# A change to a kernel

A Trainium2 kernel in raw Bass. Each change is traced through the code before it is run; then its result is given, and at the end why.

## The inputs

The reference program's inputs, by name, type and shape:

~~~text
x: float32 [16, 128, 512]
ctx_2048: float32 [16, 128, 512]
L0_xattn_w: float32 [512]
L0_xattn_u: float32 [512]
L0_ffn_gate_w: float32 [8, 512]
L0_ffn_expert_gate_w: float32 [8, 256, 512]
L0_ffn_expert_up_w: float32 [8, 256, 512]
L0_ffn_expert_down_w: float32 [8, 512, 256]
L0_ffn_shared_gate_w: float32 [1024, 512]
L0_ffn_shared_up_w: float32 [1024, 512]
L0_ffn_shared_down_w: float32 [512, 1024]
L0_ffn_shared_expert_gate_w: float32 [1, 512]
~~~

## The kernel

This version passes the check below. Parts that the changes do not touch are left out, as marked.

~~~python
from contextlib import ExitStack
import concourse.bass as bass
from concourse import mybir
F32, F16, I32, U32 = mybir.dt.float32, mybir.dt.float16, mybir.dt.int32, mybir.dt.uint32
ALU, ACT, AX = mybir.AluOpType, mybir.ActivationFunctionType, mybir.AxisListType
ds = bass.ds
P = 128
B, T, H = 16, 128, 512
E, IE, IS, TOPK = 8, 256, 1024, 2
HC = H // P
IC = IE // P
SU = IS // IE
NSLOT = (TOPK * B * T + E * (P - 1)) // P
GUW, DW = HC * 2 * IE, IC * H
UW = GUW + DW
LAG = 2
NX = LAG + 1
NB = 6
SPLIT0 = 1
XS = 1024.0
EPS = 1e-5
RN = E + 1
SHARED, ROUTER = E, E + 1
S_GU, S_D, TANH, KAPPA, YINV = range(5)
HI_LO = [(0, 0), (0, 1), (1, 0)]
WKV0 = E * UW
SH0 = WKV0 + 4 * 2 * H
N_EXP = SU * B
GATHERS = 4
PADS = B * T
LISTS = E * B
XW = H + E
TOP_STEPS, GATE_STEPS, NORM_STEPS, SCALE_STEPS = 5, 1, 4, 10
CONSTS, WKVC = 17, 6
LIST_STEPS, ZEROS, PROBS = 5, 5, 4
def wait_from(eng, sem, value):
    if not (isinstance(value, int) and value <= 0):
        eng.wait_ge(sem, value)
def span(ap, start, n):
    return ap[:, start:start + n] if isinstance(start, int) else ap[:, ds(start, n)]
def rows(dram, t):
    return dram[t * P:(t + 1) * P, :] if isinstance(t, int) else dram[ds(t * P, P), :]
def turns(eng, turn):
    for i in range(SPLIT0):
        turn(i)
    turn(SPLIT0, shared_split=True)
    turn(LAG, j=0, se=0)
    turn(LAG + 1, j=1, se=1, he=0)
    with eng.Fori(LAG + 2, LAG + E - 1) as i:
        turn(i, j=i - LAG, se=i - LAG, he=i - (LAG + 1), le=i - (LAG + 2))
    turn(LAG + E - 1, j=E - 1, he=E - 2, le=E - 3)
    turn(LAG + E, j=E, le=E - 2)
    with eng.Fori(LAG + E + 1, B - 2) as i:
        turn(i, j=i - LAG)
    turn(B - 2, j=B - 2 - LAG)
    turn(B - 1, j=B - 1 - LAG)
class Link:
    def __init__(self, eng, sem):
        self.eng, self.sem, self.n = eng, sem, 0
    def __call__(self, ins):
        self.n += 1
        ins.then_inc(self.sem, 1)
        self.eng.wait_ge(self.sem, self.n)
def build(nc, x, ctx_t, wu, wr, wgu, wd, out):
    ctx = ExitStack()
    with ctx:
        def sb(name, shape, dt=F32):
            return ctx.enter_context(nc.sbuf_tensor(name, shape, dt))
        def bank(name):
            return ctx.enter_context(nc.psum_tensor(name, [P, 512], F32))
        def sems(names):
            return [ctx.enter_context(nc.semaphore(n)) for n in names.split()]
        xn_dram = nc.dram_tensor("xn_rows", (B * T + P, XW), F32).ap()
        ids_dram = nc.dram_tensor("lists", ((LISTS + 1) * P, 1), I32).ap()
        ids_tiles = ids_dram.rearrange("(r p) a -> r (p a)", p=P)
        wall = sb("wall", [P, SH0 + SU * UW])
        wall16 = wall[:, :].bitcast(F16)
        xt = sb("xt", [P, NX * 2 * H], F16)
# ... lines 79 to 100 left out
        posi, toki, listi = sb("posi", [P, TOPK], I32), sb("toki", [P, 1], I32), sb("listi", [P, 1], I32)
        eidi, idsi, wsl = sb("eidi", [P, NSLOT], I32), sb("idsi", [P, NSLOT], I32), sb("wsl", [P, NSLOT])
        idx = [sb(f"idx{i}", [P, 1], I32) for i in range(GATHERS)]
        adx = [sb(f"adx{i}", [P, 1], I32) for i in range(2)]
        iota8, iotaj, iotap = sb("iota8", [P, E]), sb("iotaj", [P, NSLOT]), sb("iotap", [P, 1])
        half_y = sb("half_y", [P, 1])
        def taken(n, at=[0]):
            at[0] += n
            return cb[:, at[0] - n:at[0]]
        r_d, r_sum, r_inv = taken(B * E), taken(B), taken(B)
        r_cnt, r_tiles, r_end, r_off = taken(E).bitcast(I32), taken(E), taken(E), taken(E)
        r_cmp, r_eid, r_row, r_one, r_of = taken(NSLOT * E), taken(NSLOT), taken(E), taken(E), taken(2)
        ids_back, ids_float = yb[0:NSLOT, 0:P].bitcast(I32), yb[0:NSLOT, P:2 * P]
        late = [(B - NB + k) % NB for k in range(NB)]
        xg = [xb[:, k * XW:(k + 1) * XW] for k in late[0:GATHERS]]
        ye = [xb[:, k * XW:k * XW + H] for k in late[GATHERS:]]
        xe = [kb[:, :].bitcast(F16), xnb[:, :].bitcast(F16)]
        KT, YT, XT, LG = bank("KT"), bank("YT"), bank("XT"), bank("LG")
        GU = [bank("GU0"), bank("GU1")]
        HT, DN = bank("HT"), bank("DN")
        small_ld, x_ld, c_ld, e_ld = sems("small_ld x_ld c_ld e_ld")
        sh_ld, sh_lo = sems("sh_ld0 sh_ld1 sh_ld2 sh_ld3"), sems("sh_lo0 sh_lo1 sh_lo2 sh_lo3")
        xn_st, out_st, added = sems("xn_st out_st added")
        consts, tables, tables_act = sems("consts tables tables_act")
        stat1, agg1, norm1, k_rdy, k_t, kp1, exps, v1, v2 = sems(
            "stat1 agg1 norm1 k_rdy k_t kp1 exps v1 v2")
        scans, nd, rcp, ymul, y_rdy, y_t, x1_rdy, stat2, agg2, norm2 = sems(
            "scans nd rcp ymul y_rdy y_t x1_rdy stat2 agg2 norm2")
        xn_rdy, xn_t, x_hi, x_lo, logits, lg_rdy, gate_tanh, top, gated = sems(
            "xn_rdy xn_t x_hi x_lo logits lg_rdy gate_tanh top gated")
        gu, tanh, a1, h_rdy, h_t, h_hi, h_lo, dn, dn_free = sems("gu tanh a1 h_rdy h_t h_hi h_lo dn dn_free")
        sq, sq_sum, sq_red, exponents, scale_step, w_hi, w_ws, w_lo = sems(
            "sq sq_sum sq_red exponents scale_step w_hi w_ws w_lo")
        token, masked, ranked, listed, probs_st, weighed, rt, rt_exp, rt_pos, ids_zero, ids_zst, scattered, ids_ld, ids_f, ids_t, ids_rdy = sems(
            "token masked ranked listed probs_st weighed rt rt_exp rt_pos ids_zero ids_zst scattered ids_ld ids_f ids_t ids_rdy")
        gather = sems("gather0 gather1 gather2 gather3")
        idx_rdy, adx_rdy, g_t, g_hi, g_lo, wr_lo, half_rdy, waited = sems(
            "idx_rdy adx_rdy g_t g_hi g_lo wr_lo half_rdy waited")
        def wkv(t, r, n=1):
            if isinstance(t, int):
                return wall[:, WKV0 + ((t % 2) * 4 + r) * H:WKV0 + ((t % 2) * 4 + r + n) * H]
            return wall[:, ds((t % 2) * (4 * H) + (WKV0 + r * H), n * H)]
        def wkv_chunk(t, r, c):
            off = WKV0 + r * H + c * T
            if isinstance(t, int):
                return wall[:, (t % 2) * 4 * H + off:(t % 2) * 4 * H + off + T]
            return wall[:, ds((t % 2) * (4 * H) + off, T)]
        def part(buf, t):
            return buf[:, (t % 2) * H:(t % 2 + 1) * H] if isinstance(t, int) else buf[:, ds((t % 2) * H, H)]
        def xrow(t):
            return span(xb, (t % NB) * XW, H)
        def xt_row(t, lo):
            return span(xt, (t % NX) * (2 * H) + lo * H, H)
        def split(base, off, n):
            return wall16[:, 2 * base + off:2 * base + off + n] if isinstance(base, int) \
                else wall16[:, ds(base * 2 + off, n)]
        def gate_up(base, lo, c, n=1):
            return split(base, lo * GUW + c * 2 * IE, n * 2 * IE)
        def down(base, lo, c, n=1):
            return split(base, 2 * GUW + lo * DW + c * H, n * H)
        def scale(row, k):
            return span(scl, row * 5 + k, 1)
        def sh_base(s):
            return SH0 + s * UW
        def plain(eng):
            eng.sem_inc(waited, 1)
        block = ctx.enter_context(nc.Block())
        @block.sync
        def _(sp):
            def load_x(t):
                wait_from(sp, out_st, (t - (NB - 1)) * 16)
                plain(sp)
                wait_from(sp, x_ld, t * 16)
                plain(sp)
                sp.dma_start(xrow(t), rows(x, t)).then_inc(x_ld, 16)
            def load_ctx(t):
                wait_from(sp, y_rdy, t - 1)
                plain(sp)
                wait_from(sp, c_ld, t * 16)
                plain(sp)
                sp.dma_start(part(cb, t), rows(ctx_t, t)).then_inc(c_ld, 16)
            def store_xn(t):
                sp.wait_ge(xn_rdy, t + 1)
                plain(sp)
                sp.dma_start(rows(xn_dram, t)[:, 0:H], xnb[:]).then_inc(xn_st, 16)
            def store_sum(j):
                sp.wait_ge(dn_free, j + 1)
                plain(sp)
                wait_from(sp, out_st, j * 16)
                plain(sp)
                sp.dma_start(rows(out, j), xrow(j)).then_inc(out_st, 16)
# ... lines 192 to 205 left out
            load_ctx(0)
            sp.wait_ge(ids_zero, 2)
            sp.dma_start(ids_tiles[0:LISTS, :], xnb[:, 0:P].bitcast(I32)).then_inc(ids_zst, 16)
            sp.dma_start(ids_tiles[LISTS:LISTS + 1, :], xnb[0:1, 0:P].bitcast(I32)).then_inc(ids_zst, 16)
            sp.dma_start(xn_dram[PADS:PADS + P, 0:H], yb[:]).then_inc(ids_zst, 16)
            sp.dma_start(xn_dram[PADS:PADS + P, H:XW], yb[:, 0:E]).then_inc(ids_zst, 16)
            sp.dma_start(out[PADS:PADS + P, :], yb[:]).then_inc(ids_zst, 16)
            for s in range(SU):
                sp.dma_start(span(wall, (4 + s) * UW, GUW), wgu[E + s]).then_inc(sh_ld[s], 16)
# ... lines 215 to 220 left out
            load_expert(1)
            def turn(i, j=None, se=None, he=None, le=None, shared_split=False):
                is_first, is_last = isinstance(i, int) and i == 0, isinstance(i, int) and i == B - 1
                if not is_first and not is_last:
                    load_ctx(i + 1)
                if se is not None and not (isinstance(se, int) and se < 2):
                    load_expert(se)
                if not is_first:
                    store_xn(i - 1)
                if j is not None and not (isinstance(j, int) and j == 0):
                    store_sum(j - 1)
                if not (isinstance(i, int) and (i == 0 or i >= B - 2)):
                    load_x(i + 2)
            turns(sp, turn)
            store_xn(B - 1)
            sp.wait_ge(y_rdy, B)
            load_expert(E - 1)
            store_sum(B - LAG - 1)
            sp.wait_ge(rt, PROBS)
            sp.dma_start(xn_dram[0:PADS, H:XW].rearrange("(t p) e -> p t e", p=P),
                         r_d.rearrange("p (t e) -> p t e", e=E)).then_inc(probs_st, 16)
            for j in range(B - LAG, B - 1):
                store_sum(j)
            store_sum(B - 1)
# ... lines 245 to 247 left out
        def _(pool):
            link = Link(pool, consts)
            pool.memset(yb[:], 0.0).then_inc(ids_zero, 1)
            pool.iota(xnb[:, 0:P].bitcast(I32), [[1, P]], base=PADS, channel_multiplier=0).then_inc(ids_zero, 1)
            for buf in (ssq, ssqe, scf, sci):
                link(pool.memset(buf[:], 0))
# ... lines 254 to 269 left out
            def norm(t, k, stats_rdy, steps, used):
                pool.wait_ge(stats_rdy, t + 1)
                wait_from(pool, used, t)
                plain(pool)
                nc.gpsimd.tensor_scalar(nrm[:, k, 0:1], mv[:, k, 1:2], EPS, None, ALU.add).then_inc(steps, 1)
                nc.gpsimd.tensor_scalar(nrm[:, k, 1:2], mv[:, k, 0:1], -1.0, None, ALU.mult).then_inc(steps, 1)
                pool.wait_ge(steps, t * NORM_STEPS + 2)
                nc.gpsimd.tensor_tensor(nrm[:, k, 2:3], nrm[:, k, 0:1], mhalf[:], ALU.pow).then_inc(steps, 1)
                pool.wait_ge(steps, t * NORM_STEPS + 3)
                nc.gpsimd.tensor_tensor(nrm[:, k, 3:4], nrm[:, k, 1:2], nrm[:, k, 2:3], ALU.mult).then_inc(steps, 1)
            def first_product(t):
                pool.wait_ge(c_ld, t * 16 + 16)
                pool.wait_ge(exps, t + 1)
                nc.gpsimd.tensor_tensor(wkv(t, 1), wkv(t, 0), part(cb, t), ALU.mult).then_inc(v1, 1)
            def second_product(t):
                nc.gpsimd.tensor_tensor(wkv(t, 3), wkv(t, 2), part(cb, t), ALU.mult).then_inc(v2, 1)
            def expert_lo(e, k):
                raw = (e + 1) * UW + k * (GUW // 2)
                hi, lo = (gate_up(e * UW, q, 0, HC) if k < 2 else down(e * UW, q, 0, IC) for q in range(2))
                if k == 0:
                    pool.wait_ge(w_ws, e * 3 + 3)
                if k < 2:
                    half = GUW // 2
                    hi, lo = split(e * UW, k * half, half), split(e * UW, GUW + k * half, half)
                ins = nc.gpsimd.tensor_tensor(lo, span(wall, raw, GUW // 2), hi, ALU.subtract)
                if k == 2:
                    ins.then_inc(w_lo, 1)
            def scales(k, row):
                base = 0 if isinstance(k, int) and k == 0 else k * SCALE_STEPS + 1
                TS, n = nc.gpsimd.tensor_scalar, 0
                def step(ins, wait=True):
                    nonlocal n
                    n += 1
                    ins.then_inc(scale_step, 1)
                    if wait:
                        pool.wait_ge(scale_step, base + n)
                        plain(pool)
                pool.wait_ge(exponents, k * 3 + 3)
                plain(pool)
                field = [scf[:, 4 + f:5 + f] for f in range(5)]
                e_gu, e_d, h_gu, h_d, tmp = (scf[:, c:c + 1] for c in (0, 1, 2, 3, 9))
                step(TS(scf[:, 0:4], sci[:, 0:4], 1.0, None, ALU.mult))
                step(TS(scf[:, 4:6], scf[:, 2:4], -1.0, 205.0, ALU.mult, ALU.add), False)
                step(TS(field[TANH], h_gu, 38.0, None, ALU.add), False)
                step(TS(tmp, h_gu, 2.0, 83.0, ALU.mult, ALU.add), False)
                step(TS(field[YINV], e_gu, -84.0, None, ALU.add))
                step(nc.gpsimd.tensor_tensor(field[KAPPA], tmp, e_gu, ALU.subtract), False)
                step(nc.gpsimd.tensor_tensor(field[YINV], field[YINV], h_d, ALU.add))
                step(TS(field[YINV], field[YINV], 0.0, 254.0, ALU.max, ALU.min))
                step(TS(sci[:, 4:9], scf[:, 4:9], float(1 << 23), None, ALU.mult))
                step(pool.tensor_copy(span(scl, row * 5, 5).bitcast(I32), sci[:, 4:9]))
                assert n == SCALE_STEPS
            norm(0, 0, agg1, norm1, k_rdy)
            def scatter(t):
                if isinstance(t, int) and t == 0:
                    pool.wait_ge(ids_zst, ZEROS * 16)
                else:
                    pool.wait_ge(scattered, t * (TOPK * 16))
                    plain(pool)
                    pool.tensor_scalar(toki[:], toki[:], P, None, ALU.add).then_inc(token, 1)
                    pool.wait_ge(token, t)
                    plain(pool)
                pool.wait_ge(listed, t * LIST_STEPS + LIST_STEPS)
                plain(pool)
                for k in range(TOPK):
                    pool.indirect_dma_start(ids_dram, bass.IndirectOffsetOnAxis(ap=posi[:, k:k + 1], axis=0),
                                            toki[:], None).then_inc(scattered, 16)
            scales(0, ROUTER)
            nc.gpsimd.tensor_scalar(scale(ROUTER, YINV), scale(ROUTER, TANH), 2.0, None,
                                    ALU.mult).then_inc(scale_step, 1)
            def turn(i, j=None, se=None, he=None, le=None, shared_split=False):
                if not (isinstance(i, int) and i == B - 1):
                    norm(i + 1, 0, agg1, norm1, k_rdy)
                first_product(i)
                if not (isinstance(i, int) and i == 0):
                    norm(i - 1, 1, agg2, norm2, xn_rdy)
                second_product(i)
                if le is not None:
                    for k in range(3):
                        expert_lo(le, k)
                if se is not None:
                    scales(se + 2, se)
                if not (isinstance(i, int) and i < 3):
                    scatter(i - 3)
                if shared_split:
                    scales(1, SHARED)
            turns(pool, turn)
            norm(B - 1, 1, agg2, norm2, xn_rdy)
            for t in range(B - 3, B):
                scatter(t)
            scales(E + 1, E - 1)
            pool.wait_ge(scattered, TOPK * B * 16)
            pool.wait_ge(rt_pos, 2)
            pool.indirect_dma_start(ids_back, None, ids_tiles,
                                    bass.IndirectOffsetOnAxis(ap=listi[0:NSLOT, 0:1], axis=0)).then_inc(ids_ld, 16)
            pool.wait_ge(ids_rdy, 1)
            pool.wait_ge(xn_st, 16 * B)
            pool.wait_ge(probs_st, 16)
            pool.wait_ge(out_st, 16 * (B - 2))
            def gather_tile(j, r):
                if not isinstance(j, int):
                    pool.wait_ge(gather[r], (j - r) // GATHERS * 16)
                elif j >= GATHERS:
                    pool.wait_ge(gather[r], j // GATHERS * 16)
                pool.tensor_copy(idx[r][:], span(idsi, j, 1)).then_inc(idx_rdy, 1)
                wait_from(pool, weighed, j - GATHERS + 1)
                plain(pool)
                pool.wait_ge(idx_rdy, j + 1)
                plain(pool)
                pool.indirect_dma_start(xg[r], None, xn_dram, bass.IndirectOffsetOnAxis(ap=idx[r][:, 0:1], axis=0)
                                        ).then_inc(gather[r], 16)
            def add_rows(j, r):
                wait_from(pool, added, j * 16)
                plain(pool)
                pool.tensor_copy(adx[r][:], span(idsi, j, 1)).then_inc(adx_rdy, 1)
                pool.wait_ge(dn_free, j + (B + 1))
                plain(pool)
                pool.wait_ge(adx_rdy, j + 1)
# ... lines 388 to 393 left out
            for j in range(GATHERS + 1, 2 * GATHERS):
                gather_tile(j, j % GATHERS)
                add_rows(j - (GATHERS + 1), (j + 1) % 2)
            with pool.Fori(2, (NSLOT - GATHERS) // GATHERS + 1) as m:
                for r in range(GATHERS):
                    gather_tile(m * GATHERS + r, r)
# ... lines 400 to 406 left out
        def _(act):
            def square(src, junk, n, out1):
                nc.scalar.activation(junk, src, ACT.Square, accum_out=out1).then_inc(sq, 1)
# ... lines 410 to 415 left out
            def first_norm(t):
                act.wait_ge(norm1, (t + 1) * NORM_STEPS)
                wait_from(act, k_t, t)
                plain(act)
                nc.scalar.activation(kb[:], xrow(t), ACT.Identity, bias=nrm[:, 0, 3:4],
                                     scale=nrm[:, 0, 2:3]).then_inc(k_rdy, 1)
            def second_norm(t):
                act.wait_ge(norm2, (t + 1) * NORM_STEPS)
                wait_from(act, xn_t, t)
                wait_from(act, xn_st, 16 * t)
                if isinstance(t, int) and t == 0:
                    act.wait_ge(ids_zst, ZEROS * 16)
                plain(act)
                nc.scalar.activation(xnb[:], xrow(t), ACT.Identity, bias=nrm[:, 1, 3:4],
                                     scale=nrm[:, 1, 2:3]).then_inc(xn_rdy, 1)
            def both_exps(t):
                act.wait_ge(kp1, t + 1)
                wait_from(act, ymul, t - 1)
                plain(act)
                for c in range(HC):
                    nc.scalar.activation(wkv_chunk(t, 2, c), wkv_chunk(t, 1, c), ACT.Exp, bias=wkvc[:, 4, c:c + 1])
                nc.scalar.activation(wkv(t, 0), wkv(t, 1), ACT.Exp).then_inc(exps, 1)
            def act_hi(t):
                act.wait_ge(xn_t, t + 1)
                if not isinstance(t, int) or t >= NX:
                    act.wait_ge(gu, (t - NX + 1) * SU)
                plain(act)
                nc.scalar.activation(xt_row(t, 0), XT[:], ACT.Copy, scale=XS).then_inc(x_hi, 1)
# ... lines 444 to 450 left out
            def unit_tanh(n, par, row):
                act.wait_ge(gu, n + 1)
                wait_from(act, h_rdy, n - 1)
                plain(act)
                nc.scalar.activation(th[par][:], GU[par][:, 0:IE], ACT.Tanh, scale=scale(row, TANH)).then_inc(tanh, 1)
            def unit_hi(n, par):
                act.wait_ge(h_t, n + 1)
                wait_from(act, dn, n - 1)
                nc.scalar.activation(hx[par][:, 0:IE], HT[:, 0:IE], ACT.Copy).then_inc(h_hi, 1)
            def shared_square(s):
                act.wait_ge(sh_ld[s], 32)
                wait_from(act, sq_sum, 1)
                raw = (4 + s) * UW
                square(span(wall, raw, GUW), span(wall, sh_base(s), GUW), GUW, ssq[:, s:s + 1])
                square(span(wall, raw + GUW, DW), span(wall, sh_base(s) + GUW, DW), DW, ssq[:, SU + s:SU + s + 1])
# ... lines 466 to 472 left out
            def expert_square(e, k):
                if k == 0:
                    act.wait_ge(e_ld, (e + 1) * 32)
                    plain(act)
                    act.wait_ge(sq_sum, e + 2)
                act.wait_ge(sq, e * 3 + (2 * SU + 1 + k))
                plain(act)
                n = GUW // 2
                square(span(wall, (e + 1) * UW + k * n, n), junk[:], n, ssqe[:, (0, 2, 1)[k]:(0, 2, 1)[k] + 1])
            def expert_piece(e, k):
                half = GUW // 2
                raw = span(wall, (e + 1) * UW + k % 3 * half, half)
                if k == 0:
                    act.wait_ge(scale_step, e * SCALE_STEPS + (3 * SCALE_STEPS + 1))
                    plain(act)
                    wait_from(act, w_lo, e)
                    plain(act)
                if k < 3:
                    hi = split(e * UW, k * half, half) if k < 2 else down(e * UW, 0, 0, IC)
                    nc.scalar.activation(hi, raw, ACT.Copy, scale=scale(e, S_GU if k < 2 else S_D)).then_inc(w_hi, 1)
                else:
                    act.wait_ge(w_hi, e * 3 + (2 * SU + 2 + k - 3))
                    plain(act)
                    nc.scalar.activation(raw, raw, ACT.Copy, scale=scale(e, S_GU if k < 5 else S_D)).then_inc(w_ws, 1)
            first_norm(0)
            act.wait_ge(scale_step, SCALE_STEPS + 1)
            nc.scalar.activation(wr_hl[:, 0, :], wr_raw[:], ACT.Copy, scale=scale(ROUTER, S_GU)).then_inc(w_hi, 1)
            shared_square(0)
            def turn(i, j=None, se=None, he=None, le=None, shared_split=False):
                is_first, is_last = isinstance(i, int) and i == 0, isinstance(i, int) and i == B - 1
                n = None if j is None else j * SU
                def square_(k):
                    if se is not None:
                        expert_square(se, k)
                def piece(k):
                    if he is not None:
                        expert_piece(he, k)
                both_exps(i)
                if is_first:
                    shared_square(1)
                    shared_square(2)
                if n is not None and not (isinstance(j, int) and j == 0):
                    unit_hi(n - 1, 1)
                square_(0)
                if n is not None:
                    unit_tanh(n, 0, SHARED)
                if not is_first:
                    second_norm(i - 1)
                square_(1)
                if n is not None:
                    unit_hi(n, 0)
                square_(2)
                if n is not None:
                    unit_tanh(n + 1, 1, SHARED)
                if not (isinstance(i, int) and i < 2):
                    router_out(i - 2)
                if not is_first:
                    act_hi(i - 1)
                if not is_last:
                    first_norm(i + 1)
                if n is not None:
                    unit_hi(n + 1, 1)
                    piece(0)
                    unit_tanh(n + 2, 0, SHARED)
                piece(1)
                piece(2)
                if n is not None:
                    unit_hi(n + 2, 0)
                    piece(3)
                    unit_tanh(n + 3, 1, SHARED)
                piece(4)
                piece(5)
                if is_first:
                    shared_square(3)
                if shared_split:
                    for s in range(SU):
                        shared_hi(s)
            turns(act, turn)
            def shared_tile(j, beside=lambda u: None):
                n = SU * j
                unit_hi(n - 1, 1)
                for u in range(SU):
                    unit_tanh(n + u, u % 2, SHARED)
                    beside(u)
                    if u < SU - 1:
                        unit_hi(n + u, u % 2)
            def last_of_mix(u):
                if u == 0:
                    second_norm(B - 1)
                if u == 1:
                    router_out(B - 2)
                    act_hi(B - 1)
                if u == 2:
                    router_out(B - 1)
                if u == 3:
                    expert_square(E - 1, 0)
                    expert_square(E - 1, 1)
            def last_expert(u):
                if u == 1:
                    expert_piece(E - 1, 0)
                if u == 2:
                    expert_piece(E - 1, 1)
                    expert_piece(E - 1, 2)
            shared_tile(B - LAG, last_of_mix)
            act.wait_ge(rt, 1)
            nc.scalar.activation(r_d, r_d, ACT.Exp).then_inc(rt_exp, 1)
            expert_square(E - 1, 2)
            shared_tile(B - LAG + 1, last_expert)
            def gathered_hi(j, r):
                act.wait_ge(g_t, j + 1)
                wait_from(act, gu, N_EXP + j - 1)
                nc.scalar.activation(xe[r][:, 0:H], XT[:], ACT.Copy, scale=XS).then_inc(g_hi, 1)
            def expert_unit(j, r, ahead=True):
                e = act.value_load(span(eidi[0:1, :], j, 1), min_val=0, max_val=E - 1)
                if ahead:
                    gathered_hi(j + 1, 1 - r)
                unit_hi(N_EXP + j - 1, (N_EXP + 1 + r) % 2)
                unit_tanh(N_EXP + j, (N_EXP + r) % 2, e)
            act.wait_ge(rt_pos, 2)
            gathered_hi(0, 0)
            expert_unit(0, 0)
            with act.Fori(0, (NSLOT - 3) // 2) as m:
                expert_unit(m * 2 + 1, 1)
                expert_unit(m * 2 + 2, 0)
            expert_unit(NSLOT - 2, 1)
            expert_unit(NSLOT - 1, 0, ahead=False)
            unit_hi(N_EXP + NSLOT - 1, 0)
        @block.tensor
        def _(pe):
            def transposes(dst, src, n, done):
                for c in range(n):
                    ins = nc.tensor.transpose(dst[:, c * P:(c + 1) * P], src[:, c * P:(c + 1) * P], ident[:])
                ins.then_inc(done, 1)
            def keys_t(t):
                pe.wait_ge(k_rdy, t + 1)
                wait_from(pe, kp1, t)
                transposes(KT, kb, HC, k_t)
            def y_back(t):
                pe.wait_ge(y_rdy, t + 1)
                wait_from(pe, x1_rdy, t)
                transposes(YT, yb, HC, y_t)
            def xn_t_(t):
                pe.wait_ge(xn_rdy, t + 1)
                wait_from(pe, x_lo, t)
                transposes(XT, xnb, HC, xn_t)
# ... lines 618 to 638 left out
            def ranks(t):
                pe.wait_ge(masked, t * 2 + 2)
                pe.wait_ge(lg_rdy, t + 2 if not isinstance(t, int) else min(t + 2, B))
                nc.tensor.matmul(LG[:, 16:16 + E], tri[:], mask[:], start=True, stop=True)
                nc.tensor.matmul(LG[:, 16 + E:16 + 2 * E], ones[:], mask[:], start=True, stop=True).then_inc(ranked, 1)
            def products(par, lhs, base, first, last):
                for m in range(first, last):
# ... lines 646 to 649 left out
            def hidden_t(n, par):
                pe.wait_ge(h_rdy, n + 1)
                wait_from(pe, h_lo, n)
                transposes(HT, hb[par], IC, h_t)
# ... lines 654 to 673 left out
            def shared_down(j, u):
                return sh_base(u), u == 0, u == SU - 1, j
# ... lines 676 to 689 left out
            keys_t(0)
            def turn(i, j=None, se=None, he=None, le=None, shared_split=False):
                is_first, is_last = isinstance(i, int) and i == 0, isinstance(i, int) and i == B - 1
                if j is None:
                    if not is_first:
                        xn_t_(i - 1)
                    keys_t(i + 1)
                    y_back(i)
                    if is_first:
                        sum_squares(1, 2 * SU + 1, 0)
                else:
                    def beside(u):
                        if u == 0:
                            if not (isinstance(i, int) and i < 4):
                                pe.wait_ge(listed, (i - 4) * LIST_STEPS + 2)
                            router(i - 2, E + 1 if se is None else i + (2 - LAG))
                        if u == 1:
                            xn_t_(i - 1)
                        if u == 2 and not (isinstance(i, int) and i < 3):
                            ranks(i - 3)
                        if u == 2 and se is not None:
                            sum_squares(se + 2, se * 3 + (2 * SU + 4), i - 1)
                    shared_units(j, beside)
                    if not is_last:
                        keys_t(i + 1)
                    y_back(i)
            turns(pe, turn)
            def last_of_mix(u):
                if u == 0:
                    pe.wait_ge(listed, (B - 4) * LIST_STEPS + 2)
                    router(B - 2, E + 1)
                if u == 1:
                    xn_t_(B - 1)
                    ranks(B - 3)
                if u == 2:
                    pe.wait_ge(listed, (B - 3) * LIST_STEPS + 2)
                    router(B - 1)
                    ranks(B - 2)
                if u == 3:
                    pe.wait_ge(listed, (B - 2) * LIST_STEPS + 2)
                    ranks(B - 1)
            def last_steps(u):
                if u == 0:
                    pe.wait_ge(listed, (B - 1) * LIST_STEPS + 2)
                    sum_squares(1 + E, 2 * SU + 1 + 3 * E, B)
                if u == 2:
                    pe.wait_ge(ids_f, 1)
                    nc.tensor.transpose(KT[:, 0:NSLOT], ids_float, ident[0:NSLOT, 0:NSLOT]).then_inc(ids_t, 1)
            shared_units(B - LAG, last_of_mix)
            shared_units(B - LAG + 1, last_steps)
            def gathered_t(j, r):
                pe.wait_ge(gather[r], 16 * (j // GATHERS + 1) if isinstance(j, int)
                           else ((j - r) // GATHERS) * 16 + 16)
                wait_from(pe, g_lo, j)
                transposes(XT, xg[r], HC, g_t)
            def expert_of(j):
                return pe.value_load(span(eidi[0:1, :], j, 1), min_val=0, max_val=E - 1) * UW
# ... lines 747 to 755 left out
            pe.wait_ge(w_lo, E)
            pe.wait_ge(rt_pos, 2)
            gathered_t(0, 0)
            for j in range(GATHERS):
                expert_unit(j, j)
            with pe.Fori(1, (NSLOT - GATHERS) // GATHERS + 1) as m:
                for r in range(GATHERS):
                    expert_unit(m * GATHERS + r, r)
# ... lines 764 to 770 left out
        def _(dve):
            TT, STT = nc.vector.tensor_tensor, nc.vector.scalar_tensor_tensor
            def grid(ap):
                return ap.rearrange("p (c t) -> p c t", t=T)
            def keys(t):
                dve.wait_ge(k_t, t + 1)
                wait_from(dve, ymul, t - 1)
                TT(wkv(t, 1), KT[:], growth[:], ALU.subtract).then_inc(kp1, 1)
            def scan_e(t):
                dve.wait_ge(c_ld, t * 16 + 16)
                dve.wait_ge(v1, t + 1)
                nc.vector.tensor_tensor_scan(wkv(t, 0), decay[:], wkv(t, 0), 0.0, ALU.mult, ALU.add).then_inc(scans, 1)
            def scan_ev(t):
                nc.vector.tensor_tensor_scan(wkv(t, 1), decay[:], wkv(t, 1), 0.0, ALU.mult, ALU.add).then_inc(scans, 1)
            def add_now(t):
                dve.wait_ge(scans, t * 2 + 2)
                dve.wait_ge(v2, t + 1)
                now, before = grid(wkv(t, 2, 2))[:, :, 1:T], grid(wkv(t, 0, 2))[:, :, 0:T - 1]
                TT(now, now, before, ALU.add).then_inc(nd, 1)
            def reciprocals(t, first, n):
                if first == 0:
                    dve.wait_ge(nd, t + 1)
                for c in range(first, first + n):
                    a = wkv_chunk(t, 2, c)
                    nc.vector.reciprocal(a, a).then_inc(rcp, 1)
            def quotient(t):
                dve.wait_ge(rcp, t * HC + HC)
                wait_from(dve, y_t, t)
                if isinstance(t, int) and t == 0:
                    dve.wait_ge(ids_zst, ZEROS * 16)
                TT(yb[:], wkv(t, 3), wkv(t, 2), ALU.mult).then_inc(ymul, 1)
                dve.wait_ge(ymul, t + 1)
                nc.vector.tensor_scalar(grid(yb[:])[:, :, 0:1], grid(part(cb, t))[:, :, 0:1], 1.0, None,
                                        ALU.mult).then_inc(y_rdy, 1)
            def read_row(t, k, stat):
                plain(dve)
                nc.vector.bn_stats(st6[:, k, :], xrow(t)).then_inc(stat, 1)
            def mean_var(t, k, stat, agg, used):
                dve.wait_ge(stat, t + 1)
                wait_from(dve, used, t * NORM_STEPS)
                plain(dve)
                nc.vector.bn_aggr(mv[:, k, :], st6[:, k, :]).then_inc(agg, 1)
# ... lines 813 to 825 left out
            def act_lo(t):
                dve.wait_ge(x_hi, t + 1)
                STT(xt_row(t, 1), XT[:], XS, xt_row(t, 0), ALU.mult, ALU.subtract).then_inc(x_lo, 1)
            def small_steps(t=None, l=None, k=None):
                TS, base = nc.vector.tensor_scalar, None if l is None else l * LIST_STEPS
                if t is not None:
                    dve.wait_ge(lg_rdy, t + 1)
                    plain(dve)
                    nc.vector.max(mx8[:], lgt[:, 0:E]).then_inc(top, 1)
                if k is not None:
                    if not isinstance(k, int) or k > 0:
                        dve.wait_ge(scale_step, k * SCALE_STEPS + 1)
                        plain(dve)
                    dve.wait_ge(sq_sum, k + 1)
                    plain(dve)
                    if isinstance(k, int) and k == 1:
                        ins = nc.vector.tensor_reduce(scw[:], LG[:, 0:2 * SU].rearrange("p (a s) -> p a s", s=SU),
                                                      AX.X, ALU.max)
                    else:
                        ins = nc.vector.tensor_copy(scw[:], LG[:, 0:2])
                    ins.then_inc(sq_red, 1)
                if l is not None:
                    dve.wait_ge(ranked, l + 1)
                    TT(pos[:], counts[:], LG[:, 16:16 + E], ALU.add).then_inc(listed, 1)
                if t is not None:
                    dve.wait_ge(top, t * TOP_STEPS + 1)
                    plain(dve)
                    nc.vector.max_index(ix8[:], mx8[:], lgt[:, 0:E]).then_inc(top, 1)
                if k is not None:
                    dve.wait_ge(sq_red, k + 1)
                    TS(sci[:, 0:2], scw[:].bitcast(I32), 23, None, ALU.logical_shift_right).then_inc(exponents, 1)
                if l is not None:
                    dve.wait_ge(listed, base + 1)
                    TT(counts[:], counts[:], LG[:, 16 + E:16 + 2 * E], ALU.add).then_inc(listed, 1)
                    TT(pos2[:], ones2[:], pos[:].unsqueeze(1).to_broadcast([P, TOPK, E]), ALU.mult).then_inc(listed, 1)
                if t is not None:
                    dve.wait_ge(gate_tanh, t + 1)
                    TS(span(gate, t, 1), sg[:], 1.0, half_y[:], ALU.add, ALU.mult).then_inc(gated, 1)
                if k is not None:
                    dve.wait_ge(exponents, k * 3 + 1)
                    TS(sci[:, 2:4], sci[:, 0:2], 1, None, ALU.add).then_inc(exponents, 1)
                if t is not None:
                    TS(span(lga, t * E, E), lgt[:, 0:E], 1.0, None, ALU.mult).then_inc(top, 1)
                    TS(span(mxa, t, 1), mx8[:, 0:1], 1.0, None, ALU.mult).then_inc(top, 1)
                if l is not None:
                    dve.wait_ge(listed, base + 3)
                    nc.vector.tensor_reduce(posf[:], pos2[:], AX.X, ALU.add).then_inc(listed, 1)
                if k is not None:
                    dve.wait_ge(exponents, k * 3 + 2)
                    TS(sci[:, 2:4], sci[:, 2:4], 1, None, ALU.logical_shift_right).then_inc(exponents, 1)
                if t is not None:
                    dve.wait_ge(top, t * TOP_STEPS + 2)
                    wait_from(dve, masked, t * 2)
                    TS(chosen[:], ix8[:, 0:TOPK], 1.0, None, ALU.mult).then_inc(top, 1)
                if l is not None:
                    dve.wait_ge(listed, base + 4)
                    wait_from(dve, scattered, l * (TOPK * 16))
                    TS(posi[:], posf[:], 1.0, None, ALU.mult).then_inc(listed, 1)
            def choices(t):
                dve.wait_ge(top, t * TOP_STEPS + TOP_STEPS)
                wait_from(dve, listed, t * LIST_STEPS)
                TT(ones2[:], iota8[:].unsqueeze(1).to_broadcast([P, TOPK, E]),
                   chosen[:].unsqueeze(2).to_broadcast([P, TOPK, E]), ALU.is_equal).then_inc(masked, 1)
                dve.wait_ge(masked, t * 2 + 1)
                TT(mask[:], ones2[:, 0, :], ones2[:, 1, :], ALU.add).then_inc(masked, 1)
            def shared_lo(s):
                raw, base = (4 + s) * UW, sh_base(s)
# ... lines 893 to 907 left out
            def hidden(n, par, row):
                dve.wait_ge(tanh, n + 1)
                STT(th[par][:], th[par][:], 1.0, GU[par][:, 0:IE], ALU.add, ALU.mult).then_inc(a1, 1)
                dve.wait_ge(a1, n + 1)
                wait_from(dve, h_t, n - 1)
                STT(hb[par][:], th[par][:], scale(row, KAPPA), GU[par][:, IE:2 * IE], ALU.mult,
                    ALU.mult).then_inc(h_rdy, 1)
            def hidden_lo(n, par):
                dve.wait_ge(h_hi, n + 1)
                TT(hx[par][:, IE:2 * IE], HT[:, 0:IE], hx[par][:, 0:IE], ALU.subtract).then_inc(h_lo, 1)
            def accumulate(j):
                dve.wait_ge(gated, j * GATE_STEPS + GATE_STEPS)
                dve.wait_ge(dn, j * SU + SU)
                STT(xrow(j), DN[:], span(gate, j, 1), xrow(j), ALU.mult, ALU.add).then_inc(dn_free, 1)
# ... lines 922 to 928 left out
            link(nc.vector.tensor_scalar(k_[1], k_[0], -1.0, None, ALU.mult))
            link(TT(k_[2], u, k_[1], ALU.max))
            link(TT(k_[3], k_[1], k_[2], ALU.subtract))
            link(TT(k_[4], u, k_[0], ALU.add))
            link(nc.vector.tensor_scalar(k_[5], w, 0.0, None, ALU.min))
            assert link.n == WKVC
            dve.wait_ge(tables_act, 2)
            for c in range(HC):
                link(nc.vector.tensor_scalar(growth[:, c * T:(c + 1) * T], decay[:, c * T:(c + 1) * T],
                                             k_[0][:, c:c + 1], k_[3][:, c:c + 1], ALU.mult, ALU.subtract))
            for c in range(HC):
                link(nc.vector.tensor_scalar(decay[:, c * T:(c + 1) * T], decay[:, c * T:(c + 1) * T],
                                             0.0, k_[6][:, c:c + 1], ALU.is_gt, ALU.mult))
            small_steps(k=0)
            dve.wait_ge(w_hi, 1)
            STT(wr_hl[:, 1, :], wr_raw[:], scale(ROUTER, S_GU), wr_hl[:, 0, :], ALU.mult,
                ALU.subtract).then_inc(wr_lo, 1)
            def turn(i, j=None, se=None, he=None, le=None, shared_split=False):
                is_first, is_last = isinstance(i, int) and i == 0, isinstance(i, int) and i == B - 1
                n = None if j is None else j * SU
                later = n is not None and not (isinstance(j, int) and j == 0)
                keys(i)
                stats_and_residual(None if is_last else i + 1, None if is_first else i - 1)
                if not (isinstance(i, int) and i < 3):
                    choices(i - 3)
                if shared_split:
                    small_steps(k=1)
                if later:
                    hidden_lo(n - 1, 1)
                scan_e(i)
                if n is not None:
                    hidden(n, 0, SHARED)
                scan_ev(i)
                add_now(i)
                if n is not None:
                    hidden_lo(n, 0)
                if later:
                    accumulate(j - 1)
                if n is not None:
                    hidden(n + 1, 1, SHARED)
                reciprocals(i, 0, 2)
                if n is not None:
                    hidden_lo(n + 1, 1)
                reciprocals(i, 2, 1)
                if n is not None:
                    hidden(n + 2, 0, SHARED)
                reciprocals(i, 3, 1)
                quotient(i)
                if n is not None:
                    hidden_lo(n + 2, 0)
                if not is_first:
                    act_lo(i - 1)
                if isinstance(i, int) and i == 2:
                    dve.wait_ge(scale_step, 2 * SCALE_STEPS + 1)
                    nc.vector.tensor_scalar(half_y[:], scale(SHARED, YINV), 0.5, None, ALU.mult).then_inc(half_rdy, 1)
                    dve.wait_ge(half_rdy, 1)
                small_steps(None if isinstance(i, int) and i < 2 else i - 2,
                            None if isinstance(i, int) and i < 3 else i - 3, None if se is None else se + 2)
                if n is not None:
                    hidden(n + 3, 1, SHARED)
                if shared_split:
                    for s in range(SU):
                        shared_lo(s)
            turns(dve, turn)
            def shared_tile(j, beside=lambda u: None):
                n = SU * j
                hidden_lo(n - 1, 1)
                for u in range(SU):
                    hidden(n + u, u % 2, SHARED)
                    if u == 1:
                        accumulate(j - 1)
                    beside(u)
                    if u < SU - 1:
                        hidden_lo(n + u, u % 2)
            def last_of_mix(u):
                if u == 0:
# ... lines 1005 to 1014 left out
                if u == 3:
                    probabilities()
                    small_steps(l=B - 1)
            step = Link(dve, rt)
            def probabilities():
                r3 = r_d.rearrange("p (t e) -> p t e", e=E)
                dve.wait_ge(top, TOP_STEPS * B)
                step(TT(r3, lga[:, :].rearrange("p (t e) -> p t e", e=E),
                        mxa[:].unsqueeze(2).to_broadcast([P, B, E]), ALU.subtract))
                dve.wait_ge(rt_exp, 1)
                step(nc.vector.tensor_reduce(r_sum, r3, AX.X, ALU.add))
                step(nc.vector.reciprocal(r_inv, r_sum))
                step(TT(r3, r3, r_inv.unsqueeze(2).to_broadcast([P, B, E]), ALU.mult))
                assert step.n == PROBS
            def tiles_of_lists():
                TS = nc.vector.tensor_scalar
                dve.wait_ge(listed, LIST_STEPS * B)
                step(TT(r_one, counts[:], starts[:], ALU.subtract))
                step(TS(r_cnt, r_one, float(P - 1), None, ALU.add))
# ... lines 1034 to 1047 left out
                step(nc.vector.tensor_reduce(r_eid, r_cmp.rearrange("p (j e) -> p j e", e=E), AX.X, ALU.add))
                TS(eidi[:], r_eid, float(E - 1), None, ALU.min).then_inc(rt_pos, 2)
            shared_tile(B - LAG, last_of_mix)
            def route_ends(u):
                if u == 0:
                    small_steps(k=E + 1)
                    tiles_of_lists()
                if u == 1:
                    dve.wait_ge(ids_ld, 16)
                    nc.vector.tensor_copy(ids_float, ids_back).then_inc(ids_f, 1)
                if u == 2:
                    dve.wait_ge(ids_t, 1)
                    nc.vector.tensor_copy(idsi[:], KT[:, 0:NSLOT]).then_inc(ids_rdy, 1)
                if u == 3:
                    last_expert_lo(0)
            shared_tile(B - LAG + 1, route_ends)
            last_expert_lo(1)
            def gathered_lo(j, r):
                dve.wait_ge(g_hi, j + 1)
                STT(xe[r][:, H:2 * H], XT[:], XS, xe[r][:, 0:H], ALU.mult, ALU.subtract).then_inc(g_lo, 1)
            def expert_rows(j, r):
                e = dve.value_load(span(eidi[0:1, :], j, 1), min_val=0, max_val=E - 1)
                if isinstance(j, int) and j < 2:
                    dve.wait_ge(out_st, 16 * B)
                else:
                    dve.wait_ge(added, j * 16 - 16)
                dve.wait_ge(weighed, j + 1)
                dve.wait_ge(dn, j + (N_EXP + 1))
                nc.vector.tensor_scalar(ye[r], DN[:], scale(e, YINV), span(wsl, j, 1), ALU.mult,
                                        ALU.mult).then_inc(dn_free, 1)
            def expert_unit(j, q, ahead=True):
                r = q % 2
                e = dve.value_load(span(eidi[0:1, :], j, 1), min_val=0, max_val=E - 1)
                if ahead:
                    gathered_lo(j + 1, 1 - r)
                hidden_lo(N_EXP + j - 1, 1 - r)
                nc.vector.tensor_scalar(span(wsl, j, 1), span(xg[q], e + H, 1), 1.0, None, ALU.mult).then_inc(weighed, 1)
                if isinstance(j, int) and j == 1:
                    accumulate(B - 1)
                if not (isinstance(j, int) and j < 2):
                    expert_rows(j - 2, r)
                hidden(N_EXP + j, r, e)
            dve.wait_ge(rt_pos, 2)
            gathered_lo(0, 0)
            for j in range(GATHERS):
                expert_unit(j, j)
            with dve.Fori(1, (NSLOT - GATHERS) // GATHERS + 1) as m:
                for q in range(GATHERS):
                    expert_unit(m * GATHERS + q, q)
            for j in range(NSLOT // GATHERS * GATHERS, NSLOT):
                expert_unit(j, j % GATHERS, ahead=j < NSLOT - 1)
            expert_rows(NSLOT - 2, NSLOT % 2)
            hidden_lo(N_EXP + NSLOT - 1, 0)
            expert_rows(NSLOT - 1, (NSLOT - 1) % 2)
def kernel(**inputs):
    import numpy as np
    from concourse import bacc
    from concourse.bass_utils import run_bass_kernel_spmd
    def halves(gate, up):
        both = np.stack([gate.reshape(-1, IE, HC, P), up.reshape(-1, IE, HC, P)], axis=1)
        return both.transpose(0, 4, 3, 1, 2).reshape(-1, P, GUW)
    def downs(w):
        return w.reshape(-1, H, IC, P).transpose(0, 3, 2, 1).reshape(-1, P, DW)
    a = {n: np.asarray(v) for n, v in inputs.items()}
    ffn = {n[len("L0_ffn_"):]: v for n, v in a.items() if n.startswith("L0_ffn_")}
    wr = np.concatenate([ffn["gate_w"], ffn["shared_expert_gate_w"]], axis=0)
# ... lines 1114 to 1125 left out
    aps = {n: nc.dram_tensor(n, v.shape, F32, kind="ExternalInput").ap() for n, v in arrays.items()}
    out = nc.dram_tensor("out", (B * T + P, H), F32, kind="ExternalOutput").ap()
# ... lines 1128 to 1131 left out
~~~

## The check

Each version is built for the chip and then run in the instruction-level simulator with its race detector on. The run must end, and the outputs must be finite and agree with the reference within bounds. A version can fail by a data race, a semaphore race, a deadlock, NaN or inf, wrong values, a read of memory that it has not written, or a refusal by the build. The simulator fills memory that was never written with NaN and refuses most reads of bytes that still belong to an earlier tile.

## Change 1, to the kernel above

~~~diff
--- before.py
+++ after.py
@@ -344,18 +344,18 @@
                 if not (isinstance(i, int) and i == 0):
                     norm(i - 1, 1, agg2, norm2, xn_rdy)
                 second_product(i)
+                if not (isinstance(i, int) and i < 4):
+                    scatter(i - 4)
                 if le is not None:
                     for k in range(3):
                         expert_lo(le, k)
                 if se is not None:
                     scales(se + 2, se)
-                if not (isinstance(i, int) and i < 3):
-                    scatter(i - 3)
                 if shared_split:
                     scales(1, SHARED)
             turns(pool, turn)
             norm(B - 1, 1, agg2, norm2, xn_rdy)
-            for t in range(B - 3, B):
+            for t in range(B - 4, B):
                 scatter(t)
             scales(E + 1, E - 1)
             pool.wait_ge(scattered, TOPK * B * 16)
~~~

### Trace

1. The diff, in order.
   - Hunk a: in Pool's `turn`, `scatter(i - 4)` is added after `second_product(i)`, guarded by `i < 4` for plain integers. It touches `posi`, `toki`, `ids_dram` and the semaphores `scattered`, `token`, `listed`.
   - Hunk b: `scatter(i - 3)` with its `i < 3` guard is removed from behind `scales(se + 2, se)`.
   - Hunk c: the tail loop becomes `range(B - 4, B)`, which is t = 12 to 15.

2. Coverage of tiles. `turns` calls i = 0, 1, 2, 3 as integers, then `Fori(LAG + 2, LAG + E - 1)`, which is i = 4 to 8, then 9 and 10 as integers, then `Fori(11, 14)`, which is 11 to 13, then 14 and 15. `scatter(i - 4)` gives t = 0 to 4 in the first loop, 5 and 6, then 7 to 9, then 10 and 11. The tail gives 12 to 15. Every tile is scattered once, in order.

3. Does the later scatter block the Vector engine? In DVE turn i, `small_steps` with l = i-3 ends with `wait_from(dve, scattered, l * (TOPK * 16))`. At i = 5 that is 64, meaning tiles 0 and 1. Pool issues scatter(1) in its turn 5, after `second_product(5)`. Its `listed` wait is 1*5+5 = 10, which DVE turn 4 (l = 1) supplies. The Pool waits ahead of it are `agg1`, `exps` and `agg2`. `exps` needs `keys(5)`, which stands early in DVE turn 5. The body of `stats_and_residual`, which must feed the `agg` waits, is left out, but its call precedes `small_steps`. No cycle appears.

4. Is `posi` safe? DVE rewrites it for l only after `scattered` reaches l*32, so both DMAs of tile l-1 have landed. The Trainium skill's page on DMA says that a full increment means the data has landed. In the tail, t = 12 waits for `listed` 65 and t = 15 for 80, both supplied by the printed `small_steps` calls or the partly unseen `last_of_mix`. `posi` itself is closed.

5. Which branch does each trip of `scatter` take? The test is `if isinstance(t, int) and t == 0:`. In the old code, tile 0 came at the integer turn i = 3, so t was the integer 0. The branch waited on `ids_zst` and left `toki` alone. Now i = 3 is skipped by the guard, and tile 0 comes on the first trip of the Pool `Fori`, where i is a loop value. `isinstance(t, int)` is false, so the `else` branch runs for tile 0.

6. Values in that branch:
   - t = 0: wait `scattered` >= 0; `pool.tensor_scalar(toki[:], toki[:], P, None, ALU.add).then_inc(token, 1)` takes `token` from 0 to 1; then `pool.wait_ge(token, t)` waits for 0, true at once.
   - t = 1: the add takes `token` to 2; the wait is for 1, already met by the previous add.
   - t = 5, integer, at i = 9: count becomes 6, wait for 5.
   - t = 15: count becomes 16, wait for 15.
   The wait is one short on every trip. In the old code t = 1 raised `token` to 1 and waited for 1, an exact match.

7. Does another wait cover the write of `toki` before the DMA reads it? After the token wait comes `pool.wait_ge(listed, t * LIST_STEPS + LIST_STEPS)`. Only DVE raises `listed`, and it does not wait on `token`. The `plain` calls are increments of `waited` from the queue, not completions. The next instruction is `indirect_dma_start(..., toki[:], None)`, whose source is `toki`. The skill's GPSIMD page says completion gates only what waits on the instruction's semaphore, so Pool's program order does not make the add's output visible to this DMA. The write of `toki` and its DMA read are therefore unordered, from tile 0 on.

8. Is the lost `ids_zst` wait a second race on `ids_dram`? DVE's `quotient(0)` waits for `ZEROS * 16`, and the `listed` increments that Pool awaits come later on DVE. The initial list stores have landed by then, so that wait is covered.

9. The numbers would also be wrong. With the additional add, tile t scatters token ids 128*(t+1)+p, provided the initial `toki`, set in left-out lines, is p as the old code's first use implies. Tile 15 would give 2048+p, the pad rows. Even a benign timing of step 7 leaves shifted routing, and `out` would disagree with the reference.

10. Weighing. Slot coverage, `posi` and the cross-engine waits hold. The `toki` conflict is met at Pool turn 4, on the first scatter, and is structural: no wait orders the add with the DMA read. The shifted ids would show only later. The forecast is a data race on `toki` reported first, with wrong values behind it.

Verdict before the run: it fails with a data race (chance of passing: 2 in 100).

### Result

The version failed with a data race.

~~~text
RaceCondition: Single-core race (core 0)
READ(toki) without proper synchronization with prior op WRITE(toki) which is Pool instruction #116, but this READ is only synchronized with Pool instructions through #113. The current op is SDMA packets on SWDGE queue 0 (qPoolDynamic) engines 0,1,2,3,4,5,6,7,8,9,10,11,12,13,14,15 (#0 on engine 0).
Prior Instruction I-739 :  PL TensorScalarPtr out=[dt.int32@toki_set:[[1, 128], [1, 1]]] in=[dt.int32@toki_set:[[1, 128], [1, 1]], 128] op0=AluOpType.add reverse0=False op1=AluOpType.bypass reverse1=False apply_transpose=False is_tensor_scalar_addr=False is_scalar_tensor_tensor=False is_tensor_tensor_scan=False negate_second_output=False  update:S[token]++1
Current Instruction I-750 :  PL DMACopy out=[dt.int32@lists_set:[[1, 16512], [1, 1]]] in=[dt.int32@toki_set:[[1, 128], [1, 1]], dt.int32@posi_set:[[2, 128], [1, 1]], R[Pool_last_index_748]] queue=qPoolDynamic mode=Copy oob_is_err=True cce_op=AluOpType.bypass single_packet=False ant_dge_precooked=False  update:S[scattered]+=16
~~~

## Trying a fix

Steps 5 to 7 found it: WRITE(toki), Pool instruction #116 (I-739), is the add that loop tile 0 now makes; READ(toki) is the scatter DMA, I-750, synchronized only through #113 because `pool.wait_ge(token, t)` is one short. Step 9's shift shares this cause.

~~~diff
--- before.py
+++ after.py
@@ -322,12 +322,9 @@
             norm(0, 0, agg1, norm1, k_rdy)
             def scatter(t):
-                if isinstance(t, int) and t == 0:
-                    pool.wait_ge(ids_zst, ZEROS * 16)
-                else:
-                    pool.wait_ge(scattered, t * (TOPK * 16))
-                    plain(pool)
-                    pool.tensor_scalar(toki[:], toki[:], P, None, ALU.add).then_inc(token, 1)
-                    pool.wait_ge(token, t)
-                    plain(pool)
+                pool.wait_ge(scattered, t * (TOPK * 16))
+                plain(pool)
+                pool.tensor_scalar(toki[:], toki[:], P, None, ALU.add).then_inc(token, 1)
+                pool.wait_ge(token, t + 2)
+                plain(pool)
                 pool.wait_ge(listed, t * LIST_STEPS + LIST_STEPS)
                 plain(pool)
@@ -345,4 +342,10 @@
                     norm(i - 1, 1, agg2, norm2, xn_rdy)
                 second_product(i)
+                if isinstance(i, int) and i == 3:
+                    pool.wait_ge(ids_zst, ZEROS * 16)
+                    plain(pool)
+                    pool.tensor_scalar(toki[:], toki[:], P, None, ALU.subtract).then_inc(token, 1)
+                    pool.wait_ge(token, 1)
+                    plain(pool)
                 if not (isinstance(i, int) and i < 4):
                     scatter(i - 4)
~~~

Turn 3 subtracts P once, making `token` 1; the add of tile t makes it t + 2, exactly the new wait, and restores ids t*P + p if `toki` starts at p, as is likely. The `ids_zst` wait remains before every scatter. New risks are a negative intermediate in I32, small enough to be exact, and a wait or race in unprinted lines exposed by the later scatter. The printed DVE waits still name tiles already issued, so a pass is likely. Chance of passing: 87 in 100.

The patched version passed the check.

The pass confirms that the lowered start, the count `token` = t + 2 and the later scatter agree with the check; no chip run was made. It does not test the `ids_zst` wait alone. The patch cures the fault at the price of one more Pool compute instruction in turn 3, with its waits. That I-739 is the add of tile 0 is likely, since the message names no trip.

## Why change 1 failed

A DMA that Pool issues and that reads what an earlier Pool instruction wrote needs a wait that can pass only once that write has completed, or an explicit drain of Pool between them. The rule comes from the message and from the Trainium skill's GPSIMD page: completion gates only what waits on the instruction's semaphore. Before the change, tile 0 was an integer and made no add, so tile t made `token` exactly t, the count that its wait asked for.

A chip could be harmed, by the shifted ids of step 9 (not run).

The trace in hindsight. The forecast was right. Steps 5 to 7 decided it.

Step 3 is false in "The Pool waits ahead of it are `agg1`, `exps` and `agg2`": turn 5 also waits on `c_ld`, `k_rdy`, `xn_rdy` and the `norm1` and `norm2` steps. That step also rested on the left-out `stats_and_residual`, and step 4 partly on `last_of_mix`.

Step 9's second fault, ids shifted by 128, rests on an initial `toki` of p, whose lines are left out; no run reached it. The patched version lacks it, since the subtraction in turn 3 offsets the additional add, and its correct outputs fit that initial value. The result bears out step 7's answer that no other wait covered the add.

To carry over. When a call's index offset changes, recheck which trip now carries index 0: if it falls inside a `Fori` where t is a loop value, an `isinstance(t, int) and t == 0` branch is silently lost, so recount each semaphore in the other branch against its wait.
